# A change to a kernel

A Trainium2 kernel in raw Bass. Each change is traced through the code before it is run; then its result is given, and at the end why.

## The inputs

The reference program's inputs, by name, type and shape:

~~~text
x: float32 [4, 512, 128]
ctx_1024: float32 [4, 154, 128]
mask_1x1xSxS2_if1: int32 [1, 1, 512, 154]
L0_attn_Win: float32 [128, 256]
L0_attn_bin_: float32 [256]
L0_attn_Bp: float32 [256, 16]
L0_attn_Cp: float32 [16, 256]
L0_attn_Dp: float32 [256]
L0_attn_Wout: float32 [256, 128]
L0_attn_bout: float32 [128]
L0_xattn_Wq: float32 [128, 128]
L0_xattn_bq: float32 [128]
L0_xattn_Wk: float32 [128, 128]
L0_xattn_bk: float32 [128]
L0_xattn_Wv: float32 [128, 128]
L0_xattn_bv: float32 [128]
L0_xattn_Wo: float32 [128, 128]
L0_xattn_bo: float32 [128]
L0_ffn_router_w: float32 [8, 128]
L0_ffn_router_b: float32 [8]
L0_ffn_temperature: float32 [1]
L0_ffn_wg: float32 [8, 128, 256]
L0_ffn_wp: float32 [8, 128, 256]
L0_ffn_wo: float32 [8, 256, 128]
~~~

## The kernel

This version passes the check below. Parts that the changes do not touch are left out, as marked.

~~~python
from contextlib import ExitStack
import concourse.bass as bass
from concourse import mybir
P = 128
F32 = mybir.dt.float32
F32R = mybir.dt.float32r
BF16 = mybir.dt.bfloat16
I32 = mybir.dt.int32
ALU = mybir.AluOpType
ACT = mybir.ActivationFunctionType
AX = mybir.AxisListType
LN_EPS = 1e-5
DECAY = 0.9
ROUTE_EPS = 1e-8
TEMP_MIN = 0.1
SIGMOID_MAX = float(2 ** 60)
SINKHORN_ITERS = 3
MASKED = -float(2 ** 100)
def build_decoder(nc, x, ctx_seq, mask, Win, bin_, Bp, Cp, Dp, Wout, bout, Wq, bq, Wk, bk, Wv, bv,
                  Wo, bo, router_w, router_b, temperature, wg, wp, wo, out):
    NB, S, D = x.shape
    KEYS = ctx_seq.shape[1]
    INNER, STATE = Bp.shape
    E, _, FF = wg.shape
    H = 16
    DK = D // H
    T = S // P
    HI = INNER // P
    HF = FF // P
    K0 = P
    K1 = KEYS - K0
    Q = 32
    G = H // 4
    KPAD = K0 + Q
    PARTS = 3
    STACK = PARTS * PARTS * DK
    MROW = STACK
    DEEP = MROW + PARTS
    VC = Q
    QSCALE = float(DK) ** -0.5
    NBUF = 8
    LNS = ("mix", "att", "ffn")
    GB = 2
    GROUPS = NB // GB
    assert D == P and S == T * P and K1 <= Q and H * DK == D
    with ExitStack() as ctx:
        def sb(name, shape, dt=F32):
            return ctx.enter_context(nc.sbuf_tensor(name, shape, dt))
        def sem(name):
            return ctx.enter_context(nc.semaphore(name))
        def bank(name):
            return ctx.enter_context(nc.psum_tensor(name, [P, 512], F32))
        ident = sb("ident", [P, P])
        decay = sb("decay", [P, S])
        ident_bf = sb("ident_bf", [P, P], BF16)
# ... lines 56 to 80 left out
        mbiasT = sb("mbiasT", [P, S], BF16)
        mbiasT_rem = sb("mbiasT_rem", [P, S], BF16)
# ... lines 83 to 98 left out
        k_stack = [sb("k_stack%d" % i, [DEEP, H, KPAD], BF16) for i in range(2)]
        sig = sb("sig", [P, HI, S])
        xi_f = sb("xi_f", [P, HI, S])
        xi = [sb("xi_hi", [P, HI, S], F32R), sb("xi_lo", [P, HI, S], F32R)]
        mixT = sb("mixT", [P, S])
        x1 = sb("x1", [P, T, D])
        q_f = sb("q_f", [P, S])
        q_parts = sb("q_parts", [P, PARTS, S], BF16)
        nmax_mask = sb("nmax_mask", [P, T * KEYS])
        nmax = nmax_mask[:, 0:T * H].rearrange("p (t h) -> p t h", t=T)
        m_r = sb("m_r", [P, T, H])
        m_parts = sb("m_parts", [P, T, PARTS, H], BF16)
        mT = sb("mT", [PARTS * H, S], BF16)
        prob = sb("prob", [P, NBUF, S])
        wgp_raw = prob[:, 0:2 * E * FF // S, :].rearrange("p u n -> p (u n)").rearrange(
            "p (w e f) -> p w e f", w=2, e=E)
        wo_raw = ctx_in[:, :, :, :].rearrange("p b i d -> p (b i d)").rearrange("p (n m) -> p n m", n=2)
        ctxg = sb("ctxg", [P, 2, S])
        rz = sb("rz", [P, G, T, 4])
        cn = sb("cn", [P, T, D])
        x2 = sb("x2", [P, T, D])
        route = {n: sb("route_" + n, [P, GROUPS, T, GB, E]) for n in
                 ("diff", "exp", "log", "gate", "norm", "over", "tie", "rank", "pick", "w")}
        logit = route["pick"]
        rcol = {n: sb("rcol_" + n, [P, GROUPS, T, GB]) for n in ("max", "sum", "lse", "inv", "left", "kept", "kinv", "top")}
        top8 = sb("top8", [P, GROUPS, T, GB, 8])
        ecol_max = sb("ecol_max", [GB * E, 1])
# ... lines 126 to 132 left out
        q_stack = [sb("q_stack%d" % i, [P, H, S], BF16) for i in range(2)]
# ... lines 134 to 140 left out
        N = E * HF
        UNITS = NB * N
        NHID = 3
# ... lines 144 to 154 left out
        KCOL, VCOL, RCOL = slice(0, KEYS), slice(2 * P, 3 * P), slice(3 * P, 4 * P)
# ... lines 156 to 161 left out
        k_scr = [nc.dram_tensor("k_scr%d" % b, [PARTS, DK, H, KPAD], BF16, kind="Internal").ap() for b in range(NB)]
        w_scr = nc.dram_tensor("w_scr", [NB * E, S], F32, kind="Internal").ap()
        q_scr = [nc.dram_tensor("q_scr%d" % b, [PARTS, DK, H, S], BF16, kind="Internal").ap() for b in range(NB)]
# ... lines 165 to 204 left out
        def q_bank(b):
            return pA if b > 0 else pS2
        def score_bank(b, k):
            return pS[((NSA + NSB) * b + k) % len(pS)]
        def tokens_view(ps):
            return ps[:, 0:T * GB * E].rearrange("p (t b e) -> p t b e", t=T, b=GB)
        def f32(ap):
            return ap.bitcast(F32)
        def three_pass(eng, out_ap, lhs_hi, lhs_lo, rhs_hi, rhs_lo, start=True, stop=True):
            eng.matmul(out_ap, lhs_hi, rhs_hi, start=start, stop=False, skip_group_check=True)
            eng.matmul(out_ap, lhs_hi, rhs_lo, start=False, stop=False, skip_group_check=True)
            return eng.matmul(out_ap, lhs_lo, rhs_hi, start=False, stop=stop, skip_group_check=True)
        HEADS = [[0, 1, 2], [3, 4, 5], [6, 7, 8], [9, 10, 11], [12, 13], [14, 15]]
        SA_UNITS = [(qt, hs) for hs in HEADS for qt in range(T)]
        CHUNKS = [(0, 6), (6, 12), (12, 16)]
        NSA = len(SA_UNITS)
        SB_UNITS = [(g, j) for g in range(G) for j in (None, 0, 1, 2, 3)]
        NSB = len(SB_UNITS)
        LAG = 2
        WO_STEP = 2
        WO_STEPS = E // WO_STEP
        WO_COLS = WO_STEP * HF * D
        N_SMALL = 5
        EXPERT_STEP = 2
        EXPERT_STEPS = 2 * E // EXPERT_STEP
        EXPERTS_AT = [17, 18, 19, 20, 21, 22, 23, 24]
        BUSY_FROM = 6
        SECOND_AT = [0, 1, 2, 4, 5, 5, 5, 6]
        FIRST_QUERIES_AT = [6, 9, 9, 10, 11, 12, 13, 14, 15, 16, 16, 16]
        FIRST_KV_AT = [18, 18, 20, 25, 26, 26, 26, 27]
        FIRST_MIX_AT = [7, 7, 11, 13, 13, 14, 16, 16, 16, 17, 17, 18, 18, 19, 20, 20, 20, 21, 21,
                        25, 26, 28, 31, 32, 32, 33, 33]
        LAST_AT = [3, 3, 6, 6]
        QUERIES_AT = [0, 4, 4, 4, 7, 7, 8, 9, 10, 11, 11, 11]
        KV_AT = [15, 15, 17, 25, 26, 26, 26, 27]
        MIX_AT = [0, 0, 5, 9, 9, 9, 13, 13, 13, 13, 14, 14, 15, 15, 16, 15, 15, 16, 16,
                  19, 22, 24, 26, 27, 27, 28, 28]
        POST_AT = [12, 12, 14, 25, 26, 26, 26, 29, 33, 33, 33, 30]
        GROUP_AT = [6, 6, 9, 9]
        WO_AT = ([0, 0, 6, 9], [5, 8, 11, 14])
        OUT_T_AFTER = 2
        LEFT_AT = [0, 1, 1, 2, 2, 3, 4, 5, 5, 5, 7, 8, 8, 9, 8,
                   10, 11, 11, 11, 12, 12, 13, 14, 14, 15, 15, 15, 16, 16, 17, 18, 18, 18, 19, 19, 20, 21, 22, 23]
        ROUTER_AT = ([34, 35, 35, 36, 37, 38, 39, 40, 41, 42, 42, 43, 44, 45],
                     [0, 2, 3, 4, 6, 7, 8, 10, 12, 15])
        TM_PER = 7 + 2 + (SINKHORN_ITERS - 1) * 5
        ROUTE_STEPS = 12
        def mix_in(b):
            return [("norm_stats", b, "mix"), ("norm_scale", b, "mix"), ("norm", b, "mix"), ("norm_T", b, "mix"),
                    ("hi", b, "mix"), ("lo", b, "mix"), ("win", b, 0), ("exp_neg", b, 0), ("exp_neg", b, 1),
                    ("one_plus", b, 0), ("one_plus", b, 1), ("sigmoid", b, 0), ("sigmoid", b, 1), ("xi", b, 0),
                    ("xi", b, 1), ("xi_hi", b, 0), ("xi_lo", b, 0), ("xi_hi", b, 1), ("xi_lo", b, 1)]
        def mix_out(b):
            return [("mix_product", b, 0), ("mix_product", b, 1), ("scan", b, 0), ("mix_T", b, 0), ("x1", b, 0),
                    ("norm_stats", b, "att"), ("norm_scale", b, "att"), ("x1_bias", b, 0)]
        def queries(b):
            return [("norm", b, "att"), ("norm_T", b, "att"), ("hi", b, "att"), ("lo", b, "att"),
                    ("q_product", b, 0)] + [("q_split", b, n) for n in range(5)] + [
                ("q_park", b, 0), ("q_fetch", b, 0)]
        def keys_values(b):
            return [("ctx_T", b, 0), ("ctx_hi", b, 0), ("ctx_lo", b, 0), ("kv_product", b, 0), ("k_split", b, 0),
                    ("k_park", b, 0), ("k_fetch", b, 0), ("values", b, 0)]
        def last_group(b):
            return [("weigh", b, G - 1), ("copy_group", b, G - 1), ("by_token", b, G - 1), ("attn_norm", b, G - 1)]
        def router(grp):
            steps = [(name, grp, 0) for name in (
                "logits", "add_bias", "expert_max", "expert_exp", "expert_sum", "expert_ln", "expert_log", "col_max_T", "col_max",
                "col_max_back", "col_shift", "col_exp", "col_sum", "col_norm")]
            for it in range(1, SINKHORN_ITERS):
                steps += [("row_norm", grp, it), ("col_sum", grp, it), ("col_norm", grp, it)]
            return steps + [("gates", grp, 0), ("gates", grp, 1), ("gates", grp, 2), ("gates_T", grp, 0)]
        def post(b):
            return [("attn_T", b, 0), ("attn_hi", b, 0), ("attn_lo", b, 0), ("out_product", b, 0), ("x2", b, 0),
                    ("norm_stats", b, "ffn"), ("norm_scale", b, "ffn"), ("norm", b, "ffn"), ("norm_T", b, "ffn"),
                    ("hi", b, "ffn"), ("lo", b, "ffn"), ("residual", b, 0)]
        m0, o0, q0, kv0, m1 = mix_in(0), mix_out(0), queries(0), keys_values(0), mix_in(1)
        WIN, XI = m0.index(("win", 0, 0)), m0.index(("xi", 0, 0))
        STEPS = (m0[:1] + [("setup_win", 0, 0)] + m0[1:2] + [("ones", 0, 0)] + m0[2:3]
                 + [("setup_mix", 0, 0), ("mix_weights", 0, 0)] + m0[3:WIN] + [("mix_weights", 0, 1)] + m0[WIN:]
                 + [("setup_proj", 0, 0)] + kv0[:3] + o0[:2] + [("setup_mask", 0, 0)] + m1[:1] + o0[2:6] + kv0[3:5]
                 + o0[6:] + q0[:4] + kv0[5:] + q0[4:] + [("mask_T", 0, 0)] + m1[1:] + [("load_experts", 0, 0)])
        for b in range(NB):
            slots = [[] for _ in range(NSA + NSB + 3)]
            for u in range(NSA):
                slots[u].append(("scores_max", b, u))
            slots[NSA] += [("max_split", b, 0)]
            slots[NSA + 1] += [("max_T", b, 0)]
            slots[NSA + 2] += [("max_rows", b, 0)]
            B0 = NSA + 3
            slots[NSA] += [("keep_busy", b, 6)]
            for u in range(NSB):
                slots[B0 + u].append(("scores", b, u))
            def place(steps, at_slots):
                for step, slot in zip(steps, at_slots, strict=True):
                    slots[slot].append(step)
            if b == 0:
                place(mix_out(1), SECOND_AT)
            if b > 0:
                place(last_group(b - 1), LAST_AT)
            if b == 0:
                place([("split_experts", 0, n) for n in range(EXPERT_STEPS)], EXPERTS_AT)
            if b + 1 < NB:
# ... lines 307 to 309 left out
            if b + 1 < NB:
                place(keys_values(b + 1), FIRST_KV_AT if b == 0 else KV_AT)
            if b + 2 < NB:
                place(mix_in(b + 2) + mix_out(b + 2), FIRST_MIX_AT if b == 0 else MIX_AT)
            if b == NB - 2:
                place(router(0)[:len(ROUTER_AT[0])], ROUTER_AT[0])
            elif b == NB - 1:
                place([("load_wo", 0, i) for i in range(WO_STEPS)], WO_AT[0])
                place([("split_wo", 0, i) for i in range(WO_STEPS)], WO_AT[1])
                place(router(0)[len(ROUTER_AT[0]):], ROUTER_AT[1])
            for g in range(G - 1):
                place([("weigh", b, g), ("copy_group", b, g), ("by_token", b, g), ("attn_norm", b, g)],
                      [B0 + 5 * g + n for n in GROUP_AT])
            slots[B0 - 1] += [("keep_busy", b, 10)]
            STEPS += [step for slot in slots for step in slot]
        rest = last_group(NB - 1)[1:] + post(NB - 1) + router(1)
        left = [[step for step, at in zip(rest, LEFT_AT, strict=True) if at == u] for u in range(UNITS + LAG)]
        STEPS += last_group(NB - 1)[:1]
        for u in range(UNITS + LAG):
            if u < UNITS:
                STEPS.append(("expert_up", *divmod(u, N)))
            if u >= LAG:
                STEPS.append(("expert_down", *divmod(u - LAG, N)))
                if (u - LAG) % N == N - 1:
                    STEPS.append(("out_copy", (u - LAG) // N, 0))
            if u >= LAG + OUT_T_AFTER and (u - LAG - OUT_T_AFTER) % N == N - 1:
                STEPS.append(("out_T", (u - LAG - OUT_T_AFTER) // N, 0))
            STEPS += left[u]
# ... lines 338 to 340 left out
        def _(sp):
            sp.dma_start(res[:, 0, :, :], x[0].rearrange("(t p) d -> p t d", p=P)).then_inc(s_x[0], 16)
            sp.dma_start(win_raw, Win).then_inc(s_wwin, 16)
            sp.dma_start(bin_sb[:, :], bin_.rearrange("(h p) -> p h", p=P),
                         allow_slow_non_contiguous=True).then_inc(s_wwin, 16)
            sp.dma_start(cp_sb[:, :], Cp).then_inc(s_wmix, 16)
            sp.dma_start(bp_sb[:, :, :], Bp.rearrange("(h p) n -> p h n", p=P)).then_inc(s_wmix, 16)
            sp.dma_start(dp_sb[:, :], Dp.rearrange("(h p) -> p h", p=P),
                         allow_slow_non_contiguous=True).then_inc(s_wmix, 16)
            sp.dma_start(wout_raw, Wout.rearrange("(h p) d -> p h d", p=P)).then_inc(s_wmix, 16)
            sp.dma_start(rw_raw[:, :], router_w).then_inc(s_wmix, 16)
# ... lines 352 to 354 left out
            sp.dma_start(bv_row[:, :], bv.partition_broadcast(P)).then_inc(s_wproj, 16)
            sp.dma_start(ctx_in[:, :, 0, :], ctx_seq[:, 0:K0, :].rearrange("b k d -> k b d")).then_inc(s_ctx, 16)
            sp.dma_start(ctx_in[0:K1, :, 1, :], ctx_seq[:, K0:KEYS, :].rearrange("b k d -> k b d")).then_inc(s_ctx, 16)
            sp.dma_start(bout_sb[:, :], bout.rearrange("(p o) -> p o", o=1)).then_inc(s_wsmall, 16)
            sp.dma_start(bq_sb[:, :], bq.rearrange("(p o) -> p o", o=1)).then_inc(s_wsmall, 16)
# ... lines 360 to 363 left out
            sp.dma_start(res[:, 1, :, :], x[1].rearrange("(t p) d -> p t d", p=P)).then_inc(s_x[1], 16)
            def fetch_gate(b, e):
                sp.dma_start(w_wide[e], w_scr[E * b + e:E * b + e + 1, :].rearrange("o n -> (o n)").partition_broadcast(P)
                             ).then_inc(s_wide[e], 16)
            for step, b, n in STEPS:
# ... lines 369 to 381 left out
                                 wo[n * WO_STEP:(n + 1) * WO_STEP].rearrange("e (h p) d -> p e h d", p=P)
                                 ).then_inc(s_wo[n % 2], 16)
                elif step == "gates_T":
                    sp.wait_ge(s_wrow, b + 1)
                    sp.dma_start(w_scr[GB * E * b:GB * E * (b + 1), :], w_rows).then_inc(s_wscr, 16)
                    if b == 0:
                        sp.wait_ge(s_wscr, 16)
                        sp.wait_ge(s_x1b, NB)
                        sp.wait_ge(s_xn["att"], T * NB)
                        sp.wait_ge(s_scan, NB)
                        sp.wait_ge(s_tT["att"], NB)
                        sp.wait_ge(s_qscr, 16 * PARTS * NB)
                        for e in range(E):
                            if e == 4:
                                sp.wait_ge(s_pv, G * NB)
                            fetch_gate(0, e)
                    else:
                        sp.wait_ge(s_wscr, 32)
                        for e in range(E):
                            sp.wait_ge(s_gated, N * GB * b - N + HF * (e + 1))
                            fetch_gate(GB * b, e)
                elif step == "k_park":
                    sp.wait_ge(s_ksplit, 5 * b + 5)
                    sp.wait_ge(s_kones, 10)
                    for a in range(PARTS):
                        sp.dma_start(k_scr[b][a].rearrange("d h n -> h d n"), k_parts[:, a, :]).then_inc(s_kscr, 16)
                elif step == "k_fetch":
                    if b > 0:
                        sp.wait_ge(s_kst, 16 * PARTS * PARTS * b)
                    sp.wait_ge(s_kscr, 16 * PARTS * (b + 1))
                    if b >= 2:
                        sp.wait_ge(s_sb, NSB * (b - 1))
                    for a in range(PARTS):
                        for p_ in range(PARTS):
                            r0 = (a * PARTS + p_) * DK
                            sp.dma_start(k_stack[b % 2][r0:r0 + DK, :, :], k_scr[b][a]).then_inc(s_kst, 16)
                elif step == "q_park":
                    sp.wait_ge(s_qsplit, 5 * b + 5)
                    for p_ in range(PARTS):
                        sp.dma_start(q_scr[b][p_].rearrange("d h n -> h d n"), q_parts[:, p_, :]).then_inc(s_qscr, 16)
                elif step == "q_fetch":
                    if b > 1:
                        sp.wait_ge(s_qst, 16 * PARTS * (b - 1))
                    sp.wait_ge(s_qscr, 16 * PARTS * (b + 1))
                    if b >= 2:
                        sp.wait_ge(s_sb, NSB * (b - 1))
                    pieces = [(0, H)] if b > 0 else CHUNKS
                    for i, (h0, h1) in enumerate(pieces):
                        for a in range(PARTS):
                            rows = slice(a * PARTS * DK, (a + 1) * PARTS * DK)
                            sp.dma_start(q_stack[b % 2][rows, h0:h1, :],
                                         q_scr[b][:, :, h0:h1, :].rearrange("p d h n -> (p d) h n")
                                         ).then_inc(s_qst if b > 0 else s_qfirst[i], 16)
                elif step == "out_T":
                    sp.wait_ge(s_add, b + 1)
# ... lines 437 to 444 left out
        def _(pool):
            pool.memset(ident[:, :], 1.0).then_inc(s_ones, 1)
            pool.wait_ge(s_ones, 1)
            pool.affine_select(out=ident[:, :], in_=ident[:, :], compare_op=ALU.is_equal, fill=0.0, base=0,
                               pattern=[[-1, P]], channel_multiplier=1).then_inc(s_ident, 1)
            pool.memset(neghalf[:, :], -0.5).then_inc(s_nh, 1)
            pool.memset(all_ones[:, :], 1.0)
# ... lines 452 to 511 left out
        def _(act):
            act.add_instruction(mybir.InstLoadActFuncSet(name=nc.get_next_instruction_name(), act_func_set_id=6,
                                                         ins=[], outs=[]))
            act.wait_ge(s_ident, 1)
            act.copy(ident_bf[:, :], ident[:, :]).then_inc(s_identb, 1)
            for step, b, n in STEPS:
                if step == "setup_win":
# ... lines 519 to 527 left out
                elif step == "mask_T":
                    for n, dst in enumerate((mbiasT, mbiasT_rem)):
                        act.wait_ge(s_maskT, n + 1)
                        act.copy(dst[:, :], (pG_bf, pC_bf)[n][:, 0:S]).then_inc(s_maskTc, 1)
                elif step == "split_experts":
                    act.wait_ge(s_wgp, 32)
# ... lines 534 to 542 left out
                elif step == "norm" and n != "ffn" and b > 0:
# ... lines 544 to 549 left out
                    for t in range(T):
                        act.activation(xn[:, t, :], src[:, t, :], ACT.Identity, scale=ln[n]["rstd"][:, t:t + 1],
                                       bias=ln[n]["shift"][:, t:t + 1]).then_inc(s_xn[n], 1)
                elif step == "hi":
                    act.wait_ge(s_tT[n], b + 1)
# ... lines 555 to 564 left out
                    act.wait_ge(s_eplus, HI * b + n + 1)
                    act.activation(sig[:, n, :], sig[:, n, :], ACT.Ln).then_inc(s_lnp, 1)
                    act.wait_ge(s_lnp, HI * b + n + 1)
                    act.activation(sig[:, n, :], sig[:, n, :], ACT.Exp, scale=-1.0).then_inc(s_sig, 1)
                elif step == "xi_hi":
                    act.wait_ge(s_xi, HI * b + n + 1)
                    act.copy(xi[0][:, n, :], xi_f[:, n, :]).then_inc(s_xihi, 1)
                elif step == "max_rows":
                    act.wait_ge(s_mTp, b + 1)
                    if b > 0:
                        act.wait_ge(s_mrow, 16 * PARTS * b)
                    act.copy(mT[:, :], pT_bf[0:PARTS * H, 0:S]).then_inc(s_mTc, 1)
                    act.wait_ge(s_mTc, b + 1)
                    for p_ in range(PARTS):
                        act.dma_start(q_stack[b % 2][MROW + p_:MROW + p_ + 1, :, :],
                                      mT[p_ * H:(p_ + 1) * H, :]).then_inc(s_mrow, 16)
                elif step == "scores":
                    act.wait_ge(s_sb, NSB * b + n + 1)
                    before = NSB * b + n - NBUF
                    if before >= 0:
                        act.wait_ge(s_pv, before // 5 + 1)
                    else:
                        act.wait_ge(s_wsplit, EXPERT_STEPS)
                    act.activation(prob[:, (NSB * b + n) % NBUF, :], score_bank(b, NSA + n)[:, :], ACT.Exp
                                   ).then_inc(s_exp, 1)
                elif step == "copy_group":
                    act.wait_ge(s_pv, G * b + n + 1)
                    if G * b + n >= 2:
                        act.wait_ge(s_ctxtr, G * b + n - 1)
# ... lines 594 to 597 left out
                elif step == "split_wo":
                    act.wait_ge(s_sb, NSB * (NB - 1))
                    act.wait_ge(s_wo[n % 2], 16 * (n // 2 + 1))
                    act.copy(woP[0][:, n * WO_COLS:(n + 1) * WO_COLS], wo_raw[:, n % 2, :]).then_inc(s_wohi, 1)
# ... lines 602 to 625 left out
                                   ).then_inc(s_tmexp, 1)
                elif step == "expert_ln":
                    act.wait_ge(s_tm, TM_PER * b + 4)
                    act.activation(rcol["lse"][:, b, :, :], rcol["sum"][:, b, :, :], ACT.Ln).then_inc(s_tmln, 1)
                elif step == "col_exp":
                    act.wait_ge(s_tm, TM_PER * b + 7)
                    act.activation(route["gate"][:, b, :, :, :], route["exp"][:, b, :, :, :], ACT.Exp
                                   ).then_inc(s_gexp, 1)
        @block.vector
        def _(dve):
            dve.memset(decay[:, :], DECAY)
            dve.memset(seg[:, :], 1.0)
            dve.memset(mbias_rem[:, :, :, :], 0.0).then_inc(s_seg, 1)
            dve.wait_ge(s_seg, 1)
            dve.memset(seg[:, :].rearrange("p (t e) -> p t e", e=E)[:, :, 0:1], 0.0)
            def split3(src, parts, done, at, steps=range(4)):
                for n in steps:
                    dve.wait_ge(done, at + n)
                    if n in (0, 2):
                        last = dve.tensor_copy(parts(n // 2), src)
                    elif n == 1:
                        last = dve.tensor_tensor(src, src, parts(0), ALU.subtract)
                    else:
                        last = dve.tensor_tensor(parts(2), src, parts(1), ALU.subtract)
                    last.then_inc(done, 1)
            def normed(b, kind):
                return {"mix": res[:, b, :, :], "att": x1[:, :, :], "ffn": x2[:, :, :]}[kind]
            def wide(col):
                return col.unsqueeze(3).broadcast_to([P, T, GB, E])
            def col_wide(row):
                return row.unsqueeze(1).broadcast_to([P, T, GB, E])
            def gates(grp, part):
                def of(name):
                    return route[name][:, grp, :, :, :]
                def flat(name):
                    return of(name).rearrange("p t b e -> p (t b e)")
                def col(name):
                    return rcol[name][:, grp, :, :]
                def step(n, ins):
                    ins.then_inc(s_route, 1)
                    dve.wait_ge(s_route, ROUTE_STEPS * grp + n)
# ... lines 667 to 676 left out
                elif part == 1:
# ... lines 678 to 681 left out
                    dve.tensor_reduce(col("left"), of("over"), AX.X, ALU.add)
                    dve.tensor_scalar(col("top"), col("kept"), ROUTE_EPS, None, ALU.add)
                    step(7, dve.tensor_tensor_scan(flat("rank"), seg[:, :], flat("tie"), 0.0, ALU.mult, ALU.add))
                    dve.reciprocal(col("kinv"), col("top"))
                    step(8, dve.tensor_tensor(of("log"), of("rank"), wide(col("left")), ALU.add))
                else:
                    step(9, dve.scalar_tensor_tensor(out=flat("pick"), in0=flat("log"), scalar=2.0,
                                                     in1=flat("tie"), op0=ALU.is_le, op1=ALU.mult))
                    step(10, dve.tensor_tensor(of("diff"), of("pick"), of("over"), ALU.add))
                    step(11, dve.tensor_tensor(of("w"), of("diff"), of("norm"), ALU.mult))
                    step(12, dve.tensor_tensor(w_gate[:, :, grp * GB:(grp + 1) * GB, :], of("w"), wide(col("kinv")),
                                               ALU.mult))
            for step, b, n in STEPS:
                if step == "setup_win":
                    dve.wait_ge(s_winhi, 1)
                    dve.tensor_tensor(win[1][:, :], win_raw, f32(win[0][:, :]), ALU.subtract).then_inc(s_winsplit, 1)
                elif step == "setup_proj":
                    dve.wait_ge(s_projhi, 1)
                    dve.tensor_tensor(proj[1][:, :, :], pG[:, :].rearrange("p (n d) -> p n d", n=4),
                                      f32(proj[0][:, :, :]), ALU.subtract).then_inc(s_proj, 1)
                elif step == "setup_mix":
                    dve.wait_ge(s_rwhi, 1)
                    dve.wait_ge(s_wmix, 16 * 5)
                    dve.tensor_tensor(rwT[1][:, :], pC[:, HI * STATE:HI * STATE + E], f32(rwT[0][:, :]),
                                      ALU.subtract)
                    dve.tensor_tensor(bcprod[:, :, :], bp_sb[:, :, :],
                                      pC[:, 0:HI * STATE].rearrange("p (h n) -> p h n", h=HI), ALU.mult
                                      ).then_inc(s_bc, 1)
                elif step == "mix_weights" and n == 0:
                    dve.wait_ge(s_bc, 1)
                    dve.tensor_reduce(bc[:, :], bcprod[:, :, :], AX.X, ALU.add).then_inc(s_bc, 1)
                    for h in range(HI):
                        dve.tensor_scalar(wskip_f[:, h, :], wout_raw[:, h, :], dp_sb[:, h:h + 1], None, ALU.mult)
# ... lines 715 to 726 left out
                elif step == "setup_mask":
# ... lines 728 to 733 left out
                    dve.wait_ge(s_wsmall, 16 * N_SMALL)
                    dve.tensor_scalar(temp_c[:, :], temp_sb[:, :], TEMP_MIN, None, ALU.max).then_inc(s_bc, 1)
                    dve.wait_ge(s_bc, 5)
                    dve.reciprocal(rtemp[:, :], temp_c[:, :])
                elif step == "ctx_lo":
                    dve.wait_ge(s_chi, b + 1)
                    dve.tensor_tensor(cT[1][:, :], pT[:, 0:KEYS], f32(cT[0][:, :]), ALU.subtract)
                    dve.tensor_tensor(cR[1][:, :, 0:K1], pT[:, K0:KEYS].unsqueeze(1).broadcast_to([P, 4, K1]),
                                      f32(cR[0][:, :, 0:K1]), ALU.subtract).then_inc(s_clo, 1)
                elif step == "k_split":
                    dve.wait_ge(s_vps, b + 1)
                    dve.wait_ge(s_wproj, 16 * 6)
                    if b > 0:
                        dve.wait_ge(s_kscr, 16 * PARTS * b)
                    dve.tensor_scalar(k_f[:, :], pG[:, KCOL], bk_sb[:, 0:1], None, ALU.add).then_inc(s_ksplit, 1)
                    split3(k_f[:, :], lambda a: k_parts[:, a, 0:KEYS], s_ksplit, 5 * b + 1)
                elif step == "values":
                    dve.wait_ge(s_vps, b + 1)
                    dve.wait_ge(s_kones, 10)
                    if b >= 2:
                        dve.wait_ge(s_pv, G * (b - 1))
                    dve.tensor_tensor(v_main[:, b % 2, :, 0:DK], pG[:, VCOL].rearrange("p (h d) -> p h d", d=DK),
                                      bv_row[:, :].rearrange("p (h d) -> p h d", d=DK), ALU.add)
# ... lines 757 to 763 left out
                elif step == "norm_stats":
                    if n == "mix":
                        dve.wait_ge(s_x[b], 16)
                    else:
                        dve.wait_ge(s_x1 if n == "att" else s_x2, b + 1)
                    for t in range(T):
                        dve.bn_stats(ln[n]["stats"][:, t, :], normed(b, n)[:, t, :]).then_inc(s_stat[n], 1)
# ... lines 771 to 828 left out
                elif step == "scores_max":
                    qt, hs = SA_UNITS[n]
                    dve.wait_ge(s_sa, NSA * b + n + 1)
                    dve.tensor_reduce(nmax[:, qt, hs[0]:hs[-1] + 1],
                                      score_bank(b, n)[:, 0:len(hs) * KEYS].rearrange("p (h k) -> p h k", k=KEYS),
                                      AX.X, ALU.max, negate=True).then_inc(s_red, 1)
                elif step == "max_split":
                    dve.wait_ge(s_red, NSA * (b + 1))
                    if b > 0:
                        dve.wait_ge(s_mTp, b)
# ... lines 839 to 868 left out
                elif step == "expert_up":
# ... lines 870 to 874 left out
                    dve.scalar_tensor_tensor(out=gated[:, u % 2, :], in0=pGate[u % 2][:, :], scalar=0.0,
                                             in1=w_wide[n // HF], op0=ALU.max, op1=ALU.mult).then_inc(s_gated, 1)
                    dve.wait_ge(s_gated, u + 1)
                    dve.wait_ge(s_up, u + 1)
# ... lines 879 to 895 left out
                elif step == "expert_max":
                    done = TM_PER * b
                    src = route["norm"][:, b, :, :, :]
                    dve.wait_ge(s_tm, done + 1)
                    dve.tensor_reduce(rcol["max"][:, b, :, :], src, AX.X, ALU.max).then_inc(s_tm, 1)
                    dve.wait_ge(s_tm, done + 2)
                    dve.tensor_tensor(route["diff"][:, b, :, :, :], src, wide(rcol["max"][:, b, :, :]), ALU.subtract
# ... lines 903 to 907 left out
                elif step == "expert_log":
# ... lines 909 to 912 left out
                    dve.tensor_reduce(col_max[:, :, :], route["log"][:, b, :, :, :].rearrange("p t b e -> p b e t"),
                                      AX.X, ALU.max).then_inc(s_tm, 1)
                elif step == "col_max":
                    dve.wait_ge(s_cmT, b + 1)
                    dve.tensor_reduce(ecol_max[:, :], pSink[b][0:GB * E, 0:P], AX.X, ALU.max).then_inc(s_cm, 1)
                    dve.wait_ge(s_cm, 2 * b + 1)
                    dve.tensor_scalar(ecol_diag[:, :], ident[0:GB * E, 0:GB * E], ecol_max[:, 0:1], None, ALU.mult
# ... lines 920 to 933 left out
                elif step == "row_norm":
                    done = TM_PER * b + 9 + 5 * (n - 1)
                    gate = route["gate"][:, b, :, :, :]
                    dve.wait_ge(s_tm, done)
                    dve.tensor_reduce(rcol["sum"][:, b, :, :], gate, AX.X, ALU.add).then_inc(s_tm, 1)
                    dve.wait_ge(s_tm, done + 1)
                    dve.reciprocal(rcol["lse"][:, b, :, :], rcol["sum"][:, b, :, :]).then_inc(s_tm, 1)
# ... lines 941 to 945 left out
        def _(pe):
            pe.wait_ge(s_ident, 1)
            def transposes(dst, src):
                for t in range(T):
                    last = pe.transpose(dst[:, t * P:(t + 1) * P], src(t), ident[:, :])
                return last
            def bank_free(b, k):
                before = (NSA + NSB) * b + k - len(pS)
                if before >= 0:
                    row, k = divmod(before, NSA + NSB)
                    if k < NSA:
                        pe.wait_ge(s_red, NSA * row + k + 1)
                    else:
                        pe.wait_ge(s_exp, NSB * row + k - NSA + 1)
            def up(b, n):
                u = N * b + n
                e, hf = divmod(n, HF)
                cols = slice(hf * P, (hf + 1) * P)
                x3_b = [half[:, b, :] for half in x3]
                if u >= 2:
                    pe.wait_ge(s_gated, u - 1)
                three_pass(pe, pGate[u % 2][:, :], wgp[0][:, 0, e, cols], wgp[1][:, 0, e, cols], x3_b[0], x3_b[1]
                           ).then_inc(s_gp, 1)
                if u >= 2:
                    pe.wait_ge(s_hid, u - 1)
                three_pass(pe, pUp[u % 2][:, :], wgp[0][:, 1, e, cols], wgp[1][:, 1, e, cols], x3_b[0], x3_b[1]
                           ).then_inc(s_up, 1)
# ... lines 973 to 987 left out
            for step, b, n in STEPS:
# ... lines 989 to 993 left out
                elif step == "setup_mix":
                    pe.wait_ge(s_wmix, 16 * 5)
                    for h in range(HI):
                        pe.transpose(pC[:, h * STATE:(h + 1) * STATE], cp_sb[:, h * P:(h + 1) * P],
                                     ident[0:STATE, 0:STATE])
                    pe.transpose(pC[:, HI * STATE:HI * STATE + E], rw_raw[:, :], ident[0:E, 0:E]).then_inc(s_cpT, 1)
                elif step == "mask_T":
                    pe.wait_ge(s_identb, 1)
# ... lines 1002 to 1011 left out
                elif step == "ctx_T":
# ... lines 1013 to 1019 left out
                    pe.transpose(pT[:, 0:K0], ctx_in[:, b, 0, :], ident[:, :])
                    pe.transpose(pT[:, K0:KEYS], ctx_in[0:K1, b, 1, :], ident[0:K1, 0:K1]).then_inc(s_ctxT, 1)
                elif step == "kv_product":
                    pe.wait_ge(s_chi, b + 1)
# ... lines 1024 to 1034 left out
                    three_pass(pe, pG[:, RCOL], flat[0], flat[1], proj[0][:, 2, :], proj[1][:, 2, :],
                               start=False).then_inc(s_vps, 1)
                elif step == "norm_T":
                    if n == "ffn":
# ... lines 1039 to 1078 left out
                elif step == "mix_T":
                    pe.wait_ge(s_mixT, b + 1)
                    pe.wait_ge(s_clo, max(b, 1))
                    if b >= 2:
                        pe.wait_ge(s_mTc, b - 1)
                    transposes(pT, lambda t: mixT[:, t * P:(t + 1) * P]).then_inc(s_mixtr, 1)
                elif step == "q_product":
# ... lines 1086 to 1089 left out
                elif step == "scores_max":
# ... lines 1091 to 1107 left out
                    pe.matmul(dst[:, 0:len(hs) * KEYS].rearrange("p (h k) -> p h k", k=KEYS), ident_bf[:, :],
                              mbias[:, qt, :].unsqueeze(1).broadcast_to([P, len(hs), KEYS]),
                              start=False, stop=True, skip_group_check=True).then_inc(s_sa, 1)
                elif step == "keep_busy":
                    bank_free(b, NSA)
                    for _ in range(n):
                        pe.matmul(score_bank(b, NSA)[:, :], ident_bf[:, :], mbiasT[:, :], start=True, stop=True,
                                  skip_group_check=True)
                elif step == "max_T":
                    pe.wait_ge(s_msplit, 4 * b + 4)
                    pe.wait_ge(s_clo, min(b + 2, NB))
                    for t in range(T):
                        last = pe.transpose(pT_bf[0:PARTS * H, t * P:(t + 1) * P],
                                            m_parts[:, t, :, :].rearrange("p a h -> p (a h)"), ident_bf[:, :])
                    last.then_inc(s_mTp, 1)
                elif step == "scores":
                    g, j = SB_UNITS[n]
                    if n == 0:
                        pe.wait_ge(s_mrow, 16 * PARTS * (b + 1))
                    bank_free(b, NSA + n)
                    dst = score_bank(b, NSA + n)
                    if j is None:
                        for c in range(4):
                            pe.matmul(dst[Q * c:Q * (c + 1), :], k_stack[b % 2][:, 4 * g + c, K0:KPAD],
                                      q_stack[b % 2][0:DEEP, 4 * g + c, :], start=True, stop=False, skip_group_check=True)
                        bias = mbiasT_rem
                    else:
                        pe.matmul(dst[:, :], k_stack[b % 2][:, 4 * g + j, 0:K0], q_stack[b % 2][0:DEEP, 4 * g + j, :],
                                  start=True, stop=False, skip_group_check=True)
                        bias = mbiasT
                    pe.matmul(dst[:, :], ident_bf[:, :], bias[:, :], start=False, stop=True, skip_group_check=True
                              ).then_inc(s_sb, 1)
                elif step == "weigh":
                    pe.wait_ge(s_exp, NSB * b + 5 * n + 5)
                    pe.wait_ge(s_v, b + 1)
                    if n > 0:
                        pe.wait_ge(s_ctxc, G * b + n)
                    elif b > 0:
                        pe.wait_ge(s_x2, b)
                    u0 = NSB * b + 5 * n
                    pe.matmul(pC[:, :], v_rem[:, b % 2, n, :, :].rearrange("p j v -> p (j v)"),
                              prob[:, u0 % NBUF, :], start=True, stop=False, skip_group_check=True)
                    for j in range(4):
                        last = pe.matmul(pC[Q * j:Q * (j + 1), :], v_main[:, b % 2, 4 * n + j, :],
                                         prob[:, (u0 + 1 + j) % NBUF, :], start=False, stop=True,
                                         skip_group_check=True)
                    last.then_inc(s_pv, 1)
                elif step == "by_token":
                    pe.wait_ge(s_ctxc, G * b + n + 1)
# ... lines 1157 to 1193 left out
                elif step == "col_max_back":
                    pe.wait_ge(s_cm, 2 * b + 2)
                    pe.matmul(pSink[b][:, P:P + GB * E], all_ones[0:GB * E, :], ecol_diag[:, :], start=True, stop=True,
                              skip_group_check=True).then_inc(s_cmback, 1)
                elif step == "col_sum":
                    pe.wait_ge(s_gexp, b + 1)
# ... lines 1200 to 1213 left out
                elif step == "expert_up":
                    if (b, n) == (0, 0):
                        pe.wait_ge(s_wsplit, EXPERT_STEPS)
                        pe.wait_ge(s_exp, NSB * NB)
                        pe.wait_ge(s_wrow, 1)
                        pe.wait_ge(s_logit, 1)
# ... lines 1220 to 1227 left out
_INS = ["x", "ctx_1024", "mask_1x1xSxS2_if1", "L0_attn_Win", "L0_attn_bin_", "L0_attn_Bp", "L0_attn_Cp", "L0_attn_Dp",
# ... lines 1229 to 1231 left out
_OUTS = [((4, 512, 128), "float32")]
def kernel(**inputs):
# ... lines 1234 to 1239 left out
    for name in _INS:
        a = _np.ascontiguousarray(inputs[name])
        arrays[f"in_{name}_dram"] = a
        args.append(nc.dram_tensor(f"in_{name}_dram", a.shape, _mybir.dt.from_np(a.dtype), kind="ExternalInput").ap())
    for i, (shape, dtype) in enumerate(_OUTS):
        dt = _mybir.dt.from_np(_np.dtype(dtype))
        args.append(nc.dram_tensor(f"out_{i}_dram", shape, dt, kind="ExternalOutput").ap())
# ... lines 1247 to 1251 left out
~~~

## The check

Each version is built for the chip and then run in the instruction-level simulator with its race detector on. The run must end, and the outputs must be finite and agree with the reference within bounds. A version can fail by a data race, a semaphore race, a deadlock, NaN or inf, wrong values, a read of memory that it has not written, or a refusal by the build. The simulator fills memory that was never written with NaN and refuses most reads of bytes that still belong to an earlier tile.

## Change 1, to the kernel above

~~~diff
--- before.py
+++ after.py
@@ -109,6 +109,8 @@
         m_r = sb("m_r", [P, T, H])
         m_parts = sb("m_parts", [P, T, PARTS, H], BF16)
         mT = sb("mT", [PARTS * H, S], BF16)
+        head_rows = sb("head_rows", [PARTS * H, H], BF16)
+        rest_rows = sb("rest_rows", [PARTS * H, P], BF16)
         prob = sb("prob", [P, NBUF, S])
         wgp_raw = prob[:, 0:2 * E * FF // S, :].rearrange("p u n -> p (u n)").rearrange(
             "p (w e f) -> p w e f", w=2, e=E)
@@ -221,6 +223,7 @@
         SB_UNITS = [(g, j) for g in range(G) for j in (None, 0, 1, 2, 3)]
         NSB = len(SB_UNITS)
         LAG = 2
+        DIRECT, EARLY = 5, 3
         WO_STEP = 2
         WO_STEPS = E // WO_STEP
         WO_COLS = WO_STEP * HF * D
@@ -287,11 +290,10 @@
             slots = [[] for _ in range(NSA + NSB + 3)]
             for u in range(NSA):
                 slots[u].append(("scores_max", b, u))
-            slots[NSA] += [("max_split", b, 0)]
+            slots[NSA] += [("max_split", b, 0)] + [("scores_early", b, u) for u in range(EARLY)]
             slots[NSA + 1] += [("max_T", b, 0)]
             slots[NSA + 2] += [("max_rows", b, 0)]
             B0 = NSA + 3
-            slots[NSA] += [("keep_busy", b, 6)]
             for u in range(NSB):
                 slots[B0 + u].append(("scores", b, u))
             def place(steps, at_slots):
@@ -320,7 +322,6 @@
             for g in range(G - 1):
                 place([("weigh", b, g), ("copy_group", b, g), ("by_token", b, g), ("attn_norm", b, g)],
                       [B0 + 5 * g + n for n in GROUP_AT])
-            slots[B0 - 1] += [("keep_busy", b, 10)]
             STEPS += [step for slot in slots for step in slot]
         rest = last_group(NB - 1)[1:] + post(NB - 1) + router(1)
         left = [[step for step, at in zip(rest, LEFT_AT, strict=True) if at == u] for u in range(UNITS + LAG)]
@@ -400,6 +401,15 @@
                         for e in range(E):
                             sp.wait_ge(s_gated, N * GB * b - N + HF * (e + 1))
                             fetch_gate(GB * b, e)
+                elif step == "max_rows":
+                    sp.wait_ge(s_mTc, b + 1)
+                    if b > 0:
+                        sp.wait_ge(s_mrow, 16 * PARTS * b)
+                    if b >= 2:
+                        sp.wait_ge(s_sb, NSB * (b - 1))
+                    for p_ in range(PARTS):
+                        sp.dma_start(q_stack[b % 2][MROW + p_:MROW + p_ + 1, :, :],
+                                     mT[p_ * H:(p_ + 1) * H, :]).then_inc(s_mrow, 16)
                 elif step == "k_park":
                     sp.wait_ge(s_ksplit, 5 * b + 5)
                     sp.wait_ge(s_kones, 10)
@@ -574,10 +584,6 @@
                     if b > 0:
                         act.wait_ge(s_mrow, 16 * PARTS * b)
                     act.copy(mT[:, :], pT_bf[0:PARTS * H, 0:S]).then_inc(s_mTc, 1)
-                    act.wait_ge(s_mTc, b + 1)
-                    for p_ in range(PARTS):
-                        act.dma_start(q_stack[b % 2][MROW + p_:MROW + p_ + 1, :, :],
-                                      mT[p_ * H:(p_ + 1) * H, :]).then_inc(s_mrow, 16)
                 elif step == "scores":
                     act.wait_ge(s_sb, NSB * b + n + 1)
                     before = NSB * b + n - NBUF
@@ -635,6 +641,7 @@
         def _(dve):
             dve.memset(decay[:, :], DECAY)
             dve.memset(seg[:, :], 1.0)
+            dve.memset(rest_rows[:, :], 0.0)
             dve.memset(mbias_rem[:, :, :, :], 0.0).then_inc(s_seg, 1)
             dve.wait_ge(s_seg, 1)
             dve.memset(seg[:, :].rearrange("p (t e) -> p t e", e=E)[:, :, 0:1], 0.0)
@@ -692,6 +699,14 @@
                     step(12, dve.tensor_tensor(w_gate[:, :, grp * GB:(grp + 1) * GB, :], of("w"), wide(col("kinv")),
                                                ALU.mult))
             for step, b, n in STEPS:
+                if step == "max_split" and b == 0:
+                    dve.wait_ge(s_ident, 2)
+                    dve.tensor_reduce(head_rows[:, :],
+                                      ident[0:PARTS * H, 0:PARTS * H].rearrange("p (a h) -> p h a", a=PARTS),
+                                      AX.X, ALU.max)
+                    firsts = ident[0:PARTS * H, 0:PARTS * H].rearrange("p (a h) -> p h a", a=PARTS)[:, 0:4, :]
+                    dve.tensor_reduce(rest_rows[:, :].rearrange("p (c k) -> p c k", c=4)[:, :, 0:K1],
+                                      firsts.unsqueeze(2).broadcast_to([PARTS * H, 4, K1, PARTS]), AX.X, ALU.max)
                 if step == "setup_win":
                     dve.wait_ge(s_winhi, 1)
                     dve.tensor_tensor(win[1][:, :], win_raw, f32(win[0][:, :]), ALU.subtract).then_inc(s_winsplit, 1)
@@ -957,6 +972,27 @@
                         pe.wait_ge(s_red, NSA * row + k + 1)
                     else:
                         pe.wait_ge(s_exp, NSB * row + k - NSA + 1)
+            def score_products(b, n, rows):
+                g, j = SB_UNITS[n]
+                whole = rows == DEEP
+                bank_free(b, NSA + n)
+                dst = score_bank(b, NSA + n)
+                if j is None:
+                    for c in range(4):
+                        pe.matmul(dst[Q * c:Q * (c + 1), :], k_stack[b % 2][0:rows, 4 * g + c, K0:KPAD],
+                                  q_stack[b % 2][0:rows, 4 * g + c, :], start=True, stop=False, skip_group_check=True)
+                    bias = mbiasT_rem
+                else:
+                    pe.matmul(dst[:, :], k_stack[b % 2][0:rows, 4 * g + j, 0:K0],
+                              q_stack[b % 2][0:rows, 4 * g + j, :], start=True, stop=False, skip_group_check=True)
+                    bias = mbiasT
+                return pe.matmul(dst[:, :], ident_bf[:, :], bias[:, :], start=False, stop=whole, skip_group_check=True)
+            def less_max(b, n):
+                g, j = SB_UNITS[n]
+                assert g == 0
+                rows = rest_rows[:, :] if j is None else head_rows[:, j:j + 1].broadcast_to([PARTS * H, P])
+                return pe.matmul(score_bank(b, NSA + n)[:, :], rows, mT[:, :],
+                                 start=False, stop=True, skip_group_check=True)
             def up(b, n):
                 u = N * b + n
                 e, hf = divmod(n, HF)
@@ -1120,23 +1156,18 @@
                         last = pe.transpose(pT_bf[0:PARTS * H, t * P:(t + 1) * P],
                                             m_parts[:, t, :, :].rearrange("p a h -> p (a h)"), ident_bf[:, :])
                     last.then_inc(s_mTp, 1)
+                elif step == "scores_early":
+                    score_products(b, n, STACK)
                 elif step == "scores":
-                    g, j = SB_UNITS[n]
                     if n == 0:
+                        pe.wait_ge(s_mTc, b + 1)
+                    elif n == DIRECT:
                         pe.wait_ge(s_mrow, 16 * PARTS * (b + 1))
-                    bank_free(b, NSA + n)
-                    dst = score_bank(b, NSA + n)
-                    if j is None:
-                        for c in range(4):
-                            pe.matmul(dst[Q * c:Q * (c + 1), :], k_stack[b % 2][:, 4 * g + c, K0:KPAD],
-                                      q_stack[b % 2][0:DEEP, 4 * g + c, :], start=True, stop=False, skip_group_check=True)
-                        bias = mbiasT_rem
-                    else:
-                        pe.matmul(dst[:, :], k_stack[b % 2][:, 4 * g + j, 0:K0], q_stack[b % 2][0:DEEP, 4 * g + j, :],
-                                  start=True, stop=False, skip_group_check=True)
-                        bias = mbiasT
-                    pe.matmul(dst[:, :], ident_bf[:, :], bias[:, :], start=False, stop=True, skip_group_check=True
-                              ).then_inc(s_sb, 1)
+                    if n >= EARLY:
+                        last = score_products(b, n, STACK if n < DIRECT else DEEP)
+                    if n < DIRECT:
+                        last = less_max(b, n)
+                    last.then_inc(s_sb, 1)
                 elif step == "weigh":
                     pe.wait_ge(s_exp, NSB * b + 5 * n + 5)
                     pe.wait_ge(s_v, b + 1)
~~~

### Trace

1. The diff, hunk by hunk.
- Two new bf16 SBUF tensors: `head_rows` [48, 16] and `rest_rows` [48, 128].
- New constants `DIRECT, EARLY = 5, 3`.
- Slot NSA gains `scores_early` for units 0..2. Both `keep_busy` placements go (slot NSA and slot B0-1).
- SP gains a `max_rows` branch: waits on s_mTc, s_mrow, s_sb, then three DMAs from `mT` into q_stack rows 72..74, incrementing s_mrow.
- ACT `max_rows` loses its wait and those DMAs.
- DVE gains a memset of `rest_rows`, and at `max_split` of b=0 a wait `s_ident, 2` and two reductions of `ident`.
- PE gains `score_products` and `less_max`. `scores` now waits on s_mTc at n=0 and on s_mrow at n=5.

2. Constants. D=128, H=16, DK=8, STACK=3*3*8=72, DEEP=75, S=512, T=4, G=4, NB=4 (out shape 4x512x128). NSA = 6 head sets * 4 = 24, NSB = 4*5 = 20, B0 = 27. `EXPERTS_AT` has 8 entries, placed strictly against EXPERT_STEPS = 2E/2 = E, so E=8. GB=2, GROUPS=2.

3. Space: the growth is 32 + 256 bytes per partition.

4. Do the new rows give the right numbers? `m_parts` is transposed as "p (a h)", so mT row r = a*16+h. `head_rows[r, j]` is the max over a of ident[r, a*16+j], which is 1 for r = j, 16+j, 32+j. `less_max` for j then adds the three parts of head j to all 128 key rows. Group 0 has heads 0..3, and units 0..4 are exactly g=0, so the assert holds for n<5. `rest_rows` puts 1 at column 32c+k, k<K1, for head c, and leaves the pad columns at 0. Both operands are bf16, the contraction is 48 rows from partition 0, and the output is one bank. The value written into the old MROW rows of k_stack is in left-out lines; the name s_kones agrees with 1.

5. Who writes these tensors before PE reads them? DVE zeroes `rest_rows` before the s_seg memset, and its wait on s_seg comes long before the reduction. The reductions precede the DVE work of max_split. PE `max_T` waits for `s_msplit, 4*b+4`, ACT copies mT after s_mTp, and PE waits for `s_mTc, b+1` before `less_max(b, 0)`. The chain closes for b=0 and all later rows.

6. `dve.wait_ge(s_ident, 2)`: the printed increment is one, on affine_select. Pool lines 452 to 511 are left out, so whether a second exists is undecided and is not counted.

7. Does the early accumulation survive? At b=0, units 0..2 use k=24,25,26. `bank_free` waits for the old reader of each bank: s_red of units 24-len(pS) and on, all of which DVE runs before max_split. The groups stay open across max_T, which writes pT. `less_max` uses start=False over columns and quadrants already written, so it adds. Unit 3 (k=27) goes to the next bank in the ring, with its own bank_free. If len(pS) were 3, unit 3 would wait for s_exp 1, which unit 0's s_sb supplies first. No loop there.

8. Is mbiasT_rem ready for unit 0 at slot 24? ACT writes it in `mask_T`, and the later `m1` steps make PE's win product depend on ACT's `hi` of row 1, issued after it on ACT's FIFO. The removed keep_busy carried only bank_free.

9. May ACT overwrite mT for b+1 while PE still reads it? ACT waits for `s_mTp, b+2`. That transpose is issued after less_max(b, 4) on PE, and the Trainium skill's TensorE page states that MATMULs start and complete in program order. Closed. SP's DMA read is covered by ACT's wait on `s_mrow, 16*PARTS*b`.

10. q_stack rows 72..74 for b=2: SP waits `s_sb, NSB*(b-1)` = 20, the end of row 0's scores in the same buffer. Early products read rows 0..71 only. Closed.

11. Can SP reach `max_rows` in time? SP walks STEPS in order, and every earlier wait blocks it. Row b=0: slot 26 holds max_rows first, then k_park(1) and k_fetch(1), since max_rows is put into the slot list at the start. Before it SP does q_park(1) and q_fetch(1) at slot 16, which depend on row 1 work and on no row 0 scores. Row b=1: q_fetch(2) waits for s_sb ≥ 20, already reachable. Fine.

12. Row b=3, the last. `place(router(0)[len(ROUTER_AT[0]):], ROUTER_AT[1])`: router(0) has 14 + 2*3 + 3 + 1 = 24 steps. 14 go to row 2, and the remaining 10 go to slots [0,2,3,4,6,7,8,10,12,15]. The tenth is `gates_T` of group 0, slot 15. `max_rows` of b=3 is in slot 26, so SP meets gates_T first.

13. What does SP wait for in gates_T, group 0? After s_wrow and s_wscr come s_x1b, s_xn, s_scan, s_tT and s_qscr, all row 3 preparation already finished or in progress. Then the loop: `if e == 4: sp.wait_ge(s_pv, G * NB)`. E=8, so e=4 is reached, and G*NB = 16. s_pv gets one increment per `weigh`, so 16 requires weigh(3,3), the very last one.

14. What does weigh(3,3) need? `s_exp ≥ 20*3+15+5 = 80`, hence scores of row 3 up to n=19. PE at n=5 waits `s_mrow ≥ 16*3*4 = 192`. Rows 0..2 supply 144. The other 48 come from SP's max_rows of b=3, behind the blocked wait. At most weigh(3,0) can complete, giving s_pv = 13.

15. Does another engine issue those DMAs? The ACT branch lost all of them, and its only remaining act is the copy with s_mTc. Before the change ACT issued them, so SP's wait at e=4 harmed nothing. Now SP waits for s_pv 16, PE for s_mrow 192, ACT for s_sb, and DVE for later results. The cycle is closed on every schedule.

16. Weighing: the row maxima, accumulation and buffer reuse hold. The missing view of a second s_ident increment could only add an earlier hang. The cycle SP gates_T → s_pv 16 → scores(3,5) → s_mrow 192 → SP max_rows is certain from printed lines. The run is expected to stop in the last row with engines waiting on each other.

Verdict before the run: it deadlocks (chance of passing: 3 in 100).

### Result

The version deadlocked.

~~~text
DeadlockException: Deadlock detected!
simulate(): machine quiescent with 15 timeline(s) still parked — deadlock:
  Core 0: DVE is stuck at I-1585 (TensorReduce, kernel.py:704): ident_ready (Sem108) is 1 and must be >= 2. Everything found on this core that adds to it has run; PL I-314 (TensorScalarAffineSelect, kernel.py:458) is the last in program order.
  Core 0: PE is stuck at I-3059 (EventSemaphore,
~~~

## Trying a fix

The message stops DVE at the TensorReduce of kernel.py:704 because Sem108, ident_ready, holds 1 against the 2 demanded by `dve.wait_ge(s_ident, 2)`. Everything that adds to it has run, last Pool's affine_select. PE's line is cut. The change added this wait; the first completed increment already makes `ident` ready, so the repair is a count of 1. Steps 13 to 15 give the next fault: SP's group 0 `gates_T` waits for s_pv 16 before SP reaches row 3's `max_rows`, whose DMAs weigh(3, 3) needs. Fetches 4 to 7, with that wait, must follow those DMAs. Placing them there keeps all max-row DMAs on SP; returning row 3's to ACT would also do, but would undo part of the change.

~~~diff
--- before.py
+++ after.py
@@ -393,7 +393,5 @@
                         sp.wait_ge(s_tT["att"], NB)
                         sp.wait_ge(s_qscr, 16 * PARTS * NB)
-                        for e in range(E):
-                            if e == 4:
-                                sp.wait_ge(s_pv, G * NB)
+                        for e in range(4):
                             fetch_gate(0, e)
                     else:
@@ -411,4 +409,8 @@
                         sp.dma_start(q_stack[b % 2][MROW + p_:MROW + p_ + 1, :, :],
                                      mT[p_ * H:(p_ + 1) * H, :]).then_inc(s_mrow, 16)
+                    if b == NB - 1:
+                        sp.wait_ge(s_pv, G * NB)
+                        for e in range(4, E):
+                            fetch_gate(0, e)
                 elif step == "k_park":
                     sp.wait_ge(s_ksplit, 5 * b + 5)
@@ -701,5 +703,5 @@
             for step, b, n in STEPS:
                 if step == "max_split" and b == 0:
-                    dve.wait_ge(s_ident, 2)
+                    dve.wait_ge(s_ident, 1)
                     dve.tensor_reduce(head_rows[:, :],
                                       ident[0:PARTS * H, 0:PARTS * H].rearrange("p (a h) -> p h a", a=PARTS),
~~~

The count of 1 is reached by affine_select, and SP now issues row 3's three DMAs before waiting for s_pv 16, so both stops go. All eight gate fetches still run once, in order, and before group 1's. No space is added. The run never passed DVE's first reduction, so the early sums and the broadcast operands are untested; they are the remaining risk. Chance of passing: 77 in 100.

The patched version passed the check.

The pass bears out both repairs together, though no run tried either repair alone and the patched version was not run on a chip. "The run never passed DVE's first reduction" holds only for the first of the two reductions that the change adds: row 0's `scores_max` reductions come earlier in DVE's queue. The products of `scores_early` also stand before `max_T` on PE, so the first run may have issued them, but it finished none of the early sums. The patch cures the faults: a count that is supplied, and fetches 4 to 7 behind row 3's max-row DMAs on SP. These fetches already waited for the last `weigh`, so it gives up no overlap that the change meant to keep, and the early sums stay.

## Why change 1 failed

A wait above the total of all increments never ends; the code and the message give this, and the Trainium skill's hang page lists unsatisfiable waits as a usual cause. Before the change DVE had no such wait here, and PE and ACT waited for 1. A chip would hang too (not run), because the count is fixed by the program.

The second rule is that an engine issues its queue in order, so a wait must not stand before work on which it depends. Until the change, ACT's queue carried the max-row DMAs past SP's wait.

The trace in hindsight. The trace reached the outcome by a different cause from the one reported. Step 6 quoted the deciding wait but left it "undecided" because Pool lines were left out; the message settles it.

Step 16's "expected to stop in the last row" is false: DVE stops before row 0's `max_split`. Step 5's "The chain closes for b=0" holds as an order, but the run does not get through that chain, since DVE never passes the wait in front of the reductions.

Steps 12 to 15 recount correctly but for one number. Step 14's "At most weigh(3,0) can complete, giving s_pv = 13" is false: `GROUP_AT` puts `weigh` (3, 0) at slot B0+6, behind `scores` (3, 5) at slot B0+5, where PE already waits for `s_mrow`, so `s_pv` stops at 12. The cycle holds all the same, since 12 is below 16. The failing run did not get that far, and the patched version lacks the cycle. Step 8 leans on PE waits in left-out lines.

To carry over. When a change adds a wait on an existing semaphore, total every increment of it and compare with the threshold. When DMAs move to another engine's in-order queue, check that no earlier wait on that queue depends on them.
